# A change to a kernel

A Trainium2 kernel in raw Bass. Each change is traced through the code before it is run; then its result is given, and at the end why.

## The inputs

The reference program's inputs, by name, type and shape:

~~~text
L0_attn_hidden_states: float32 [1, 4096, 256]
L0_attn_position_embeddings: float32 [25, 256]
L0_attn_Wq: float32 [256, 256]
L0_attn_Wk: float32 [256, 256]
L0_attn_Wv: float32 [256, 256]
L0_attn_Wpost: float32 [256, 256]
L0_attn_Wrel: float32 [256, 256]
L0_attn_per_dim_scale: float32 [32]
L0_ffn_norm_weight: float32 [256]
L0_ffn_router_weight: float32 [8, 256]
L0_ffn_gate_up_weight: float32 [8, 1408, 256]
L0_ffn_down_weight: float32 [8, 256, 704]
L0_ffn_residual_alpha: float32 []
~~~

## The kernel

This version passes the check below. Parts that the changes do not touch are left out, as marked.

~~~python
from contextlib import ExitStack
import numpy as np
import concourse.bass as bass
from concourse import mybir
ALU = mybir.AluOpType
ACT = mybir.ActivationFunctionType
F32 = mybir.dt.float32
F32R = mybir.dt.float32r
I32 = mybir.dt.int32
AX_X = mybir.AxisListType.X
P = 128
T, D = 4096, 256
KD = D // P
H, DH = 8, 32
HM = 5
HC = P // DH
CHUNK, PAST = 12, 12
CTX = CHUNK + PAST
NPOS = CTX + 1
# ... lines 20 to 23 left out
GB = 9
GQ = GB * CHUNK
GK = GQ + PAST
NWIN = 3
NG = -(-(-(-T // CHUNK)) // GB)
# ... lines 29 to 33 left out
E, HID = 8, 704
TT = T // P
NB = (2 * T + E * (P - 1)) // P
NB_MIN = 2 * T // P
HALF = HID // 2
HCH = -(-HID // P)
HIDP = HCH * P
GU_COLS = KD * 2 * HID
WC = GU_COLS + HCH * D
NRING = 3
HI, LO = 0, 1
PASSES = ((HI, HI), (HI, LO), (LO, HI))
REST = HID - (HCH - 1) * P
NPC = 4
# ... lines 48 to 53 stand in the diff
TB = 8
# ... lines 55 to 72 stand in the diff
    c[:, C_ONE:C_ONE + P] = 1.0
    c[:, C_IOTA:C_IOTA + P] = p[None, :]
    blk = np.repeat(ORDER, CHUNK)
    before = blk[PAST:][None, :] - blk[:, None]
    c[:GK, C_MASK:C_MASK + GQ] = (before >= 0) & (before <= 1)
    c[:, C_TOK:C_TOK + TT] = P * np.arange(TT)[None, :] + p[:, None] + 1
    c[:, C_OOB] = OOB + 1 + p
    c[:, C_BLK:C_BLK + NB] = P * np.arange(NB)[None, :]
    c[:, C_EXP:C_EXP + E] = np.arange(E)[None, :]
    row = (blk + 1) * CHUNK + np.tile(np.arange(CHUNK), GB + 1)
    c[row, C_IN + np.arange(GK)] = 1.0
    c[np.arange(GK), C_OUT + np.roll(row, -PAST)] = 1.0
    key = np.arange(GK)
# ... lines 86 to 92 stand in the diff
            n = 4 * int(np.prod(shape[1:]))
            if at is None:
                at = cursor[0]
                cursor[0] += -(-n // 32) * 32
            return nc.alloc_sbuf_tensor_at(name, shape, dt, offset=at)
        def sem(name):
            return ctx.enter_context(nc.semaphore(name))
        psum = ctx.enter_context(nc.psum_tensor("psum", [P, 8, 512], F32))
        const = sb("const", [P, NC])
        att_w = sb("att_w", [P, 2, KD, D])
        WQ, WK = range(2)
        vp_w = sb("vp_w", [P, 2, 2, KD, D], F32R)
        WV, WP = range(2)
        rel_bd = sb("rel_bd", [P, KD, HC, NPOS])
        q_scale = sb("q_scale", [P, 8])
        gat_i = sb("gat_i", [P, NB], I32)
        sca_i = sb("sca_i", [P, NB], I32)
        slot_w = sb("slot_w", [P, NB])
        blk_slot = sb("blk_slot", [1, NB], I32)
# ... lines 112 to 133 stand in the diff
        sizes = dict(win=(NWIN + 1) * D, xnT=2 * KD * GK, qT=4 * KD * GQ, kT=4 * KD * GK, bd=2 * H * NPOS,
# ... lines 135 to 145 stand in the diff
        kT = at["kT"].rearrange("p (b k n) -> p b k n", b=4, k=KD)
        v1 = at["v1"].rearrange("p (b h n) -> p b h n", b=5, h=H)
        bd = at["bd"].rearrange("p (b n h) -> p b n h", b=2, h=H)
        spread = at["rep"].rearrange("p (b h n) -> p b h n", b=2, h=H)
        relT = at["relT"].rearrange("p (b k n) -> p b k n", b=2, k=KD)
        shifted = at["shb"].rearrange("p (b a n h) -> p b a n h", b=2, h=H, a=2)
        ex = at["ex"].rearrange("p (b h n) -> p b h n", b=2, h=H)
        o_sb = at["o"].rearrange("p (h n) -> p h n", h=H)
        res = at["res"].rearrange("p (b d) -> p b d", b=2)
        xv = sb("xv", [P, 2, KD, GK], F32R)
        oT_hi = sb("oT_hi", [P, KD, GK], F32R)
        oT_lo = sb("oT_lo", [P, KD, GK], F32R)
        xT = sb("xT", [P, 2, 2, KD, P], F32R, at=arena_at)
        hT = sb("hT", [P, 2, 2, HCH, P], F32R, at=arena_at + 4 * 4 * KD * P)
# ... lines 160 to 165 stand in the diff
        small = sb("small", [P, 8, TT])
        e8 = sb("e8", [P, 8, E])
        e8i = sb("e8i", [P, 3, E], I32)
        sl_i = sb("sl_i", [P, 4, TT], I32)
        al = sb("al", [P, 2])
        be = spare[0:1, 0:3, :].rearrange("p a n -> p (a n)")[:, 0:NB * E].rearrange("p (n e) -> p n e", e=E)
        bef = sb("bef", [1, 4, NB])
        rden = sb("rden", [P, H])
        tab = spare[:, 13, 0:3 * NB].rearrange("p (a n) -> p a n", n=NB)
# ... lines 175 to 187 stand in the diff
        s_vpw = sem("s_vpw")
        s_vph = sem("s_vph")
# ... lines 190 to 193 left out
        s_raw = [sem(f"s_raw{i}") for i in range(NST)]
        s_hi = sem("s_hi")
        s_spl = sem("s_spl")
        s_wst = [sem(f"s_wst{i}") for i in range(PCS)]
        s_w = sem("s_w")
        s_st = sem("s_st")
        s_rt = sem("s_rt")
# ... lines 201 to 210 stand in the diff
        s_ea = sem("s_ea")
        s_cnt = sem("s_cnt")
# ... lines 213 to 218 left out
        s_win = [sem(f"s_win{i}") for i in range(NWIN + 1)]
# ... lines 220 to 224 left out
        s_stok = sem("s_stok")
        s_t = sem("s_t")
        s_te = sem("s_te")
        s_q = sem("s_q")
# ... lines 229 to 239 left out
        s_ex = sem("s_ex")
# ... lines 241 to 253 left out
        s_g = [sem(f"s_g{i}") for i in range(NXG)]
        s_xt = sem("s_xt")
# ... lines 256 to 259 left out
        s_sg = sem("s_sg")
        s_h = sem("s_h")
# ... lines 262 to 268 left out
        TPS = 4
        S_R = TT // TPS + 1
        S_HOT = S_R + 5
        S_OH = S_R + 11
        NBAT = 2 * TT // TB
# ... lines 274 to 280 stand in the diff
            return min((g + 1) * GQ, T) - g * GQ
        def stores(g, b):
            return sum(i % 2 == b for i in range(g + 1))
# ... lines 284 to 296 stand in the diff
                eng.wait_ge(s_xn, t + 1)
            else:
                eng.wait_ge(s_xnd, t - XND + 1)
        def logit_tiles(s):
            return range(TPS * (s - 1), TPS * s) if 1 <= s and TPS * s <= TT else range(0)
# ... lines 302 to 314 stand in the diff
            while t0 < end:
                n = min(end, (t0 // P + 1) * P) - t0
                rows.append((t0 // P, t0 % P, t0 - (g * GQ - PAST), n))
                t0 += n
            return rows
        def windows(g):
            return sum(len(near_rows(i)) if i < NWIN else 1 for i in range(g + 1) if window(i) == window(g))
# ... lines 322 to 329 left out
        def _(sp):
            def load_part(i):
                first, last = PARTS[i]
                sp.dma_start(x_all[:, first:last, :], tile_rows(x, i)).then_inc(s_x[i], 16)
# ... lines 334 to 340 stand in the diff
            for i, w in enumerate((wv, wpost)):
                sp.dma_start(vp_raw[:, i, :, :], w.rearrange("(k p) e -> p k e", p=P)).then_inc(s_vpw, 16)
            load_part(2)
            sp.dma_start(pos_s[:, :, :], pos_t.rearrange("(k p) e -> p k e", p=P)).then_inc(s_rb, 16)
            sp.dma_start(wrel_s, wrel.rearrange("(k p) e -> p k e", p=P)).then_inc(s_rb, 16)
            sp.dma_start(rt_w[:, 0, :, :], router_t.rearrange("(k p) e -> p k e", p=P)).then_inc(s_small, 16)
            for k in range(KD):
                sp.dma_start(nwp[:, k:k + 1], norm_w[:, k * P:(k + 1) * P].rearrange("a p -> p a")).then_inc(s_small, 16)
            sp.dma_start(al[:, 0:1], alpha.to_broadcast([P, 1])).then_inc(s_small, 16)
            sp.wait_ge(s_ini, 6)
            for g in range(NWIN):
                for tile, first, row, n in near_rows(g):
                    sp.wait_ge(s_xn, tile + 1)
                    sp.dma_start(win[row:row + n, window(g), :], xn_all[first:first + n, tile, :]).then_inc(
# ... lines 355 to 357 left out
            def rows_stored(done, g):
                for i, (first, last) in enumerate(PARTS):
                    if max(g * GQ - PAST, 0) < last * P and (g + 1) * GQ > first * P:
                        sp.wait_ge(done[i], 16)
            def load_window(g):
                b = window(g)
                if b < NWIN:
                    sp.wait_ge(s_t, g - NWIN + 1)
# ... lines 366 to 372 stand in the diff
                sp.dma_start(xw[PAST:PAST + tokens(g), g % NXW, :], x[g * GQ:g * GQ + tokens(g), :]).then_inc(
                    s_xr[g % NXW], 16)
            def flat_out(g):
                sp.wait_ge(s_bde, g + 1)
                sp.dma_start(bd_d[g], bd[0:GQ, g % 2, :, :].rearrange("q n h -> q (n h)")).then_inc(s_bdw[g % 2], 16)
            def shift_in(g):
                b = g % 2
                sp.wait_ge(s_bdw[b], 16 * (g // 2 + 1))
                if g >= 2:
                    sp.wait_ge(s_rep, g - 1)
                src = bd_d[g].rearrange("(n c) f -> n (c f)", c=CHUNK)[:, 0:CHUNK * CTX * H].rearrange(
# ... lines 384 to 386 left out
                sp.dma_start(dst[0:r, 0:half], src[0:NODD, :, half:2 * half]).then_inc(s_band[b], 16)
                sp.dma_start(dst[0:r, half:2 * half], src[0:NODD, :, 0:half]).then_inc(s_band[b], 16)
                sp.dma_start(dst[r:GQ, :], src[NODD:GB]).then_inc(s_band[b], 16)
            def load_expert(e, i):
                sp.wait_ge(s_w, 1 + 16 * ((e - NRING) * LPE + i))
                half, cols = i // NPC, slice(i % NPC * PC, (i % NPC + 1) * PC)
                sp.dma_start(w_ring[:, e % NRING, half, cols].bitcast(F32), w_split[e, :, half, cols]).then_inc(s_w, 16)
            load_x(0)
            load_x(1)
            for s in range(NG + NSTEP):
# ... lines 397 to 402 left out
                if 5 <= s:
                    g = s - 5
                    sp.wait_ge(s_r2, g + 1)
                    sp.dma_start(out[g * GQ:g * GQ + tokens(g), :], res[PAST:PAST + tokens(g), g % 2, :]).then_inc(
# ... lines 407 to 409 left out
            sp.wait_ge(s_tab, 7)
            for i in range(PCS):
                sp.wait_ge(s_wst[i], 16 * split_stores(NSPL + i))
            for e in range(NRING, E):
                done = sp.value_load(first_blk[0:1, e - 2:e - 1], min_val=1, max_val=NB)
                sp.wait_ge(s_dn, done)
                for i in range(LPE):
                    load_expert(e, i)
            sp.wait_ge(s_w, 1 + 16 * (E - NRING) * LPE)
            for i in range(2):
# ... lines 420 to 428 stand in the diff
                pool.tensor_tensor(xw[0:GK, g % NXW, :], xw[0:GK, g % NXW, :], win[0:GK, window(g), :],
                                   ALU.add).then_inc(s_xs, 1)
            def split(n):
                e, cols = piece(n)
                hi, lo = w_ring[:, split_slot(e), HI, cols], w_ring[:, split_slot(e), LO, cols]
                pool.wait_ge(s_hi, n + 1)
                pool.tensor_tensor(lo, raw[:, n % NST, :], hi.bitcast(F32), ALU.subtract).then_inc(s_spl, 1)
                if e >= NRING:
                    pool.wait_ge(s_spl, n + 1)
                    pool.dma_start(w_split[e, :, :, cols], w_ring[:, split_slot(e), :, cols].bitcast(F32)).then_inc(
# ... lines 439 to 447 stand in the diff
            pool.memset(win[:, NWIN, :], 0.0).then_inc(s_ini, 1)
            pool.memset(v1[:, :, :, DH:HV], 1.0).then_inc(s_ini, 1)
            pool.memset(o_sb[:, :, :], 0.0).then_inc(s_ini, 1)
            pool.memset(spread[:, :, :, :], 0.0).then_inc(s_ini, 1)
            pool.memset(xw[:, :, :], 0.0).then_inc(s_ini, 1)
            pool.wait_ge(s_vph, 1)
            pool.tensor_tensor(vp_w[:, LO, :, :, :], vp_raw[:, :, :, :], vp_w[:, HI, :, :, :].bitcast(F32),
                               ALU.subtract).then_inc(s_vpl, 1)
# ... lines 456 to 462 stand in the diff
                if s < NG:
                    add_x(s)
                if 0 <= s - 3 < NG:
                    g = s - 3
                    pool.wait_ge(s_ex, g + 1)
# ... lines 468 to 477 stand in the diff
                pool.wait_ge(s_y, b + 1)
                pool.wait_ge(s_sc, 16 * b)
                pool.indirect_dma_start(
                    out=out, out_offset=bass.IndirectOffsetOnAxis(ap=sca_i[:, b:b + 1], axis=0),
                    in_=y[:, b % 2, :], in_offset=None, bounds_check=T - 1, oob_is_err=False,
# ... lines 483 to 494 left out
        def _(act):
            act.wait_ge(s_qs, 1)
            act.activation(q_scale[:, 3:4], q_scale[:, 2:3], ACT.Exp, scale=-1.0).then_inc(s_ea, 1)
            act.wait_ge(s_qs, 2)
            act.activation(q_scale[:, 5:6], q_scale[:, 4:5], ACT.Ln).then_inc(s_ea, 1)
            def deviation(i):
                first, last = CHUNKS[i]
                act.wait_ge(s_st, i + 1)
                act.activation(small[:, 0, first:last], small[:, 1, first:last], ACT.Sqrt).then_inc(s_sq, 1)
            def normalise(first, last):
                for t in range(first, last):
                    act.activation(xn_all[:, t, :], x_all[:, t, :], ACT.Identity, bias=small[:, 6, t:t + 1],
                                   scale=small[:, 2, t:t + 1]).then_inc(s_xn, 1)
            def store_xn(i):
                first, last = PARTS[i]
# ... lines 510 to 524 stand in the diff
            def normed_evac(t):
                act.wait_ge(s_nt, t + 1)
                if t >= 2:
                    act.wait_ge(s_lg, t - 1)
                act.activation(nrmT[:, t % 2, :, :], psum[:, 4, D:2 * D].rearrange("p (k n) -> p k n", k=KD),
# ... lines 530 to 544 stand in the diff
                deviation(i)
                act.wait_ge(s_nb, i + 1)
# ... lines 547 to 550 left out
            def round_x(b):
                act.wait_ge(s_xt, b + 1)
# ... lines 553 to 556 left out
                for k in range(KD):
                    ins = act.activation(xT[:, b % 2, HI, k, :], psum[:, x_bank(b), k * P:(k + 1) * P], ACT.Copy,
                                         scale=nwp[:, k:k + 1])
                ins.then_inc(s_xte, 1)
            def evac_x(g):
# ... lines 562 to 566 left out
                act.activation(xnT[:, g % 2, :, :], turned, ACT.Copy).then_inc(s_te, 1)
            def repeat(g):
# ... lines 569 to 573 left out
                act.activation(spread[0:GQ, g % 2, :, 0:CTX],
                               shifted[0:GQ, g % 2, :, :, :].rearrange("p a n h -> p h (a n)"), ACT.Copy).then_inc(s_rep, 1)
            act.wait_ge(s_qs, 3)
# ... lines 577 to 584 stand in the diff
                    deviation(2)
                if s == 3:
# ... lines 587 to 589 left out
                if s == S_R + 1:
                    act.wait_ge(s_ra, 1)
                    act.activation(tile8(2), tile8(1), ACT.Exp).then_inc(s_ea, 1)
                if 0 <= s - 3 < NG:
                    g = s - 3
                    act.wait_ge(s_s, g + 1)
                    sc = psum[0:GK, 0:HC, 0:KD * GQ]
                    act.activation(sc, sc, ACT.Tanh, scale=1.0 / SOFTCAP).then_inc(s_th, 1)
                    act.wait_ge(s_th, g + 1)
                    if g >= 2:
# ... lines 600 to 605 stand in the diff
                    repeat(s - 2)
                if s < NG:
# ... lines 608 to 610 left out
                    if s >= 5:
# ... lines 612 to 623 stand in the diff
                        act.wait_ge(s_s, s - 3)
# ... lines 625 to 630 stand in the diff
                        load_raw(n)
# ... lines 632 to 639 stand in the diff
            def silu(b):
                act.wait_ge(s_gt, b + 1)
# ... lines 642 to 648 stand in the diff
                    act.wait_ge(s_dn, b - 1)
# ... lines 650 to 657 left out
        def _(dve):
# ... lines 659 to 663 left out
            def row(i, shape):
# ... lines 665 to 670 stand in the diff
            dve.wait_ge(s_ea, 1)
# ... lines 672 to 683 left out
            dve.tensor_scalar(q_scale[:, 0:1], q_scale[:, 6:7], float(Q_SCALE), None, ALU.mult).then_inc(s_qs, 1)
# ... lines 685 to 695 left out
            def spread_of(i):
# ... lines 697 to 700 left out
                dve.scalar_tensor_tensor(out=small[:, 6, c], in0=mean[:, c], scalar=-1.0, in1=small[:, 2, c],
                                         op0=ALU.mult, op1=ALU.mult).then_inc(s_nb, 1)
            def token_scale():
# ... lines 704 to 707 left out
                dve.reciprocal(s_tok[:, :], small[:, 3, :]).then_inc(s_stok, 1)
# ... lines 709 to 711 left out
            def layernorm(t):
                dve.tensor_scalar(xn_all[:, t, :], x_all[:, t, :], mean[:, t:t + 1], small[:, 2, t:t + 1],
                                  ALU.subtract, ALU.mult).then_inc(s_xnd, 1)
            dve.wait_ge(s_small, 16 * 4)
            dve.tensor_tensor(rt_w[:, 1, :, :], rt_w[:, 0, :, :],
                              nwp[:, :].rearrange("p (k a) -> p k a", a=1).to_broadcast([P, KD, E]),
                              ALU.mult).then_inc(s_rtw, 1)
# ... lines 719 to 723 left out
            def routing():
                dve.wait_ge(s_lg, TT)
                dve.wait_ge(s_stok, 1)
# ... lines 727 to 779 left out
                dve.tensor_scalar(in_use[:, 0:1], e8i[0:1, 1, E - 1:E], 7, None, ALU.logical_shift_right).then_inc(s_tab, 1)
                dve.tensor_scalar(in_use[:, 1:2], e8i[0:1, 1, E - 1:E], 3, None, ALU.logical_shift_right).then_inc(s_tab, 1)
# ... lines 782 to 807 left out
                dve.tensor_scalar(blk_load[:, :], bef[:, 3, :], 16.0 * LPE, 1.0, ALU.mult, ALU.add).then_inc(s_tab, 1)
# ... lines 809 to 816 left out
                for j in range(NBAT):
# ... lines 818 to 825 left out
                    dve.tensor_tensor(ohb[j % 2][:, :, 0, :], ohb[j % 2][:, :, 0, :],
                                      per(const[:, C_TOK + t:C_TOK + t + TB], NB), ALU.mult).then_inc(s_oh, 1)
                yield
                dve.wait_ge(s_inv, 2 * TT)
# ... lines 830 to 833 left out
                link(dve.tensor_scalar(tab[:, 2, :], tab[:, 0, :], 0.0, const[:, C_OOB:C_OOB + 1], ALU.is_equal,
                                       ALU.mult))
# ... lines 836 to 838 left out
            def hidden(b):
                dve.wait_ge(s_up, b + 1)
# ... lines 841 to 850 stand in the diff
                    ins = dve.scalar_tensor_tensor(out=xT[:, b % 2, LO, k, :], in0=psum[:, x_bank(b), k * P:(k + 1) * P],
                                                   scalar=nwp[:, k:k + 1], in1=xT[:, b % 2, HI, k, :].bitcast(F32),
                                                   op0=ALU.mult, op1=ALU.subtract)
                ins.then_inc(s_xtl, 1)
            route = routing()
            def rest_v(g):
                dve.wait_ge(s_te, g + 1)
# ... lines 858 to 860 left out
            for s in range(NG + NSTEP):
# ... lines 862 to 867 left out
                if 0 <= s - 4 < NG:
# ... lines 869 to 871 left out
                    dve.reciprocal(rden[0:GQ, :], pv[:, :, DH:HV].rearrange("p h n -> p (h n)")).then_inc(s_rc, 1)
# ... lines 873 to 875 left out
                    dve.tensor_tensor(o_sb[0:GQ, :, :], pv[:, :, 0:DH],
                                      rden[0:GQ, :].rearrange("p (h n) -> p h n", n=1).to_broadcast([GQ, H, DH]),
                                      ALU.mult).then_inc(s_o, 1)
                if 0 <= s - 3 < NG:
                    g = s - 3
                    dve.wait_ge(s_ex, g + 1)
                    dve.tensor_tensor(ex[0:GK, g % 2, HM:H, :], ex[0:GK, g % 2, HM:H, :],
                                      mask.rearrange("p (a n) -> p a n", a=1).to_broadcast([GK, H - HM, GQ]),
                                      ALU.mult).then_inc(s_mkd, 1)
# ... lines 885 to 901 left out
                if 0 <= s - 2 < NG:
# ... lines 903 to 906 left out
                    dve.tensor_copy(relT[:, g % 2, :, :],
                                    psum[:, 3, 0:KD * GQ].rearrange("p (k n) -> p k n", k=KD)).then_inc(s_rte, 1)
                if s + 1 < NG:
                    rest_v(s + 1)
                if s < NG:
# ... lines 912 to 914 left out
                    dve.tensor_scalar(kT[:, s % 4, :, :], psum[:, 1, 0:KD * GK].rearrange("p (k n) -> p k n", k=KD),
                                      float(K_SCALE), None, ALU.mult).then_inc(s_ke, 1)
# ... lines 917 to 919 left out
                    dve.tensor_copy(bd[0:GQ, s % 2, :, :],
                                    psum[0:GQ, 5, D:D + H * NPOS].rearrange("p (h n) -> p n h", h=H)).then_inc(s_bde, 1)
# ... lines 922 to 932 left out
            def rest_h(b):
# ... lines 934 to 938 left out
                dve.tensor_copy(hT[REST:P, b % 2, HI, HCH - 1, :],
                                hT[REST:P, b % 2, LO, HCH - 1, :].bitcast(F32)).then_inc(s_htb, 1)
            def weigh(b):
# ... lines 942 to 944 left out
                dve.tensor_scalar(y[:, b % 2, :], psum[:, 6, 0:D], slot_w[:, b:b + 1], None, ALU.mult).then_inc(s_y, 1)
# ... lines 946 to 951 left out
        @block.tensor
# ... lines 953 to 958 stand in the diff
                    pe.wait_ge(s_nte, u + 1)
                    if u == 0:
                        pe.wait_ge(s_rtw, 1)
                    for k in range(KD):
                        ins = mm(psum[:, 4, u * E:(u + 1) * E], nrmT[:, u % 2, k, :], rt_w[:, 1, k, :], k == 0, k == KD - 1)
                    ins.then_inc(s_lg, 1)
# ... lines 965 to 971 stand in the diff
                hot = spare[:, 12, :]
                mm(psum[:, 4, 0:TT * E], tri, hot, True, True).then_inc(s_cnt, 1)
                mm(psum[:, 4, TT * E:2 * TT * E], ones, hot, True, True).then_inc(s_cnt, 1)
# ... lines 975 to 980 left out
            def turn(g):
                pe.wait_ge(s_win[window(g)], 16 * windows(g))
                if g:
                    pe.wait_ge(s_te, g)
                    pe.wait_ge(s_xvl, g)
# ... lines 986 to 992 stand in the diff
                pe.wait_ge(s_g[b % NXG], 16 * (b // NXG + 1))
# ... lines 994 to 997 left out
                    pe.wait_ge(s_ve, NG)
# ... lines 999 to 1005 stand in the diff
                slots[b] = pe.value_load(blk_slot[0:1, b:b + 1], min_val=0, max_val=NRING - 1)
                pe.wait_ge(s_xtl, b + 1)
                for j in (0, 1, 2, 3) if b else (2, 3, 0, 1):
                    if b and j == 0:
                        pe.wait_ge(s_sg, b)
                    if b and j == 2:
                        pe.wait_ge(s_h, b)
                    if not b and j == 2:
                        pe.wait_ge(s_ex, NG)
                    for k in range(KD):
                        for px, pw in PASSES:
                            first = (k * 2 * HID) + j * HALF
# ... lines 1018 to 1025 left out
            def turn_h(b):
                pe.wait_ge(s_h, b + 1)
                if b:
# ... lines 1029 to 1036 stand in the diff
                pe.wait_ge(s_htb, b + 1)
                if b:
                    pe.wait_ge(s_y, b)
                slot = slots[b] if b < NB_MIN else pe.value_load(blk_slot[0:1, b:b + 1], min_val=0, max_val=NRING - 1)
                for c in range(HCH):
                    for ph, pw in PASSES if c < HCH - 1 else PASSES[:2]:
                        first = GU_COLS + c * D
# ... lines 1044 to 1047 left out
            def values(g):
                pe.wait_ge(s_mkd, g + 1)
                pe.wait_ge(s_ve, g + 1)
                if g:
                    pe.wait_ge(s_ote, g)
                for h in (*range(HM, H), *range(HM)):
                    if h == 0:
                        pe.wait_ge(s_mk, g + 1)
                    head = HC * (h % KD) + h // KD
                    ins = mm(psum[0:GQ, 6, head * HV:(head + 1) * HV], ex[0:GK, g % 2, h, :], v1[0:GK, g % 5, head, :],
                             True, True)
                ins.then_inc(s_pv, 1)
# ... lines 1060 to 1068 left out
            def scores(g):
                if g:
                    pe.wait_ge(s_ex, g)
                pe.wait_ge(s_qe, min(g + 3, NG))
                pe.wait_ge(s_rte, g + 1)
                pe.wait_ge(s_te, min(g + 4, NG))
# ... lines 1075 to 1080 left out
                for k in range(KD):
                    for i in range(HC):
                        r = slice(DH * i, DH * (i + 1))
                        ins = mm(psum[0:GK, i, k * GQ:(k + 1) * GQ], kT[r, g % 4, k, :], qT[r, g % 4, k, :], False, k == KD - 1)
                ins.then_inc(s_s, 1)
            def turn_biases(g):
                pe.wait_ge(s_rep, g + 1)
# ... lines 1088 to 1121 stand in the diff
                    pe.wait_ge(s_bde, s)
                    pe.wait_ge(s_ve, s)
                pe.wait_ge(s_xvl, s + 1)
                for k in range(KD):
                    for px, pw in PASSES:
                        ins = mm(psum[0:GK, 5, 0:D], xv[:, px, k, :], vp_w[:, pw, WV, k, :],
                                 k == 0 and (px, pw) == PASSES[0], k == KD - 1 and (px, pw) == PASSES[-1])
                ins.then_inc(s_v, 1)
            def biases(s):
                pe.wait_ge(s_qe, s + 1)
                pe.wait_ge(s_ve, s + 1)
                for k in range(KD):
# ... lines 1134 to 1140 stand in the diff
                for k in range(KD):
                    ins = mm(psum[:, 3, m * NPOS:(m + 1) * NPOS], wrel_s[:, k, m * P:(m + 1) * P], pos_s[:, k, :],
# ... lines 1143 to 1147 left out
            for s in range(NG + NSTEP):
                if s == NG + 3:
                    pe.wait_ge(s_spl, NSPL - 1)
                    gate_up(0)
# ... lines 1152 to 1157 stand in the diff
                if lt:
                    logits(lt[0])
                if s == S_R:
                    logits(TT)
                if 0 <= s - 4 < NG:
# ... lines 1163 to 1170 stand in the diff
                    turn_out(s - 4)
                if 0 <= s - 2 < NG:
                    turn_biases(s - 2)
# ... lines 1174 to 1182 stand in the diff
                    pe.wait_ge(s_qs, 3 + KD * HC)
                if s < NG:
# ... lines 1185 to 1191 stand in the diff
            pe.wait_ge(s_spl, NSPL)
            blocks = pe.value_load(in_use[0:1, 0:1], min_val=NB_MIN, max_val=NB)
# ... lines 1194 to 1204 left out
def kernel(**inputs):
# ... lines 1206 to 1211 left out
    arrays = {
# ... lines 1213 to 1219 left out
        "dim_scale": np.ascontiguousarray(arr("L0_attn_per_dim_scale").reshape(DH, 1)),
        "norm_w": np.ascontiguousarray(arr("L0_ffn_norm_weight").reshape(1, D)),
        "router_t": turned(arr("L0_ffn_router_weight"), 1, 0),
        "w_raw": weights(arr("L0_ffn_gate_up_weight"), arr("L0_ffn_down_weight")),
        "alpha": np.ascontiguousarray(arr("L0_ffn_residual_alpha").reshape(1, 1)),
        "const": constants(),
# ... lines 1226 to 1233 stand in the diff
    program(nc, *args)
    r = _run(nc, [{"in_" + n: a for n, a in arrays.items()}], core_ids=[0])
    return r.results[0]["out"].reshape(1, T, D)
~~~

## The check

Each version is built for the chip and then run in the instruction-level simulator with its race detector on. The run must end, and the outputs must be finite and agree with the reference within bounds. A version can fail by a data race, a semaphore race, a deadlock, NaN or inf, wrong values, a read of memory that it has not written, or a refusal by the build. The simulator fills memory that was never written with NaN and refuses most reads of bytes that still belong to an earlier tile. The race detector takes semaphore waits and drains, with what follows from them, as order. Queue order serves between TensorE's matmuls and transposes, except in the row-tile case below; on another engine it does not order a compute instruction's write after an earlier compute instruction's read, whatever the distance. It also counts as data races, when nothing orders them, two engines on one PSUM bank and 32-partition quadrant, reads included; two matmuls from different row tiles of one tiling mode into one bank and quadrant; and two Pool instructions in which different Q7 cores both read or both write the same 16 partitions, the cores being counted from each operand's start partition. A wait on an engine's compute instruction covers its earlier compute instructions. Most reads of SBUF or PSUM bytes last written under another tensor's name are refused, padding included.

## Change 1, to the kernel above

~~~diff
--- before.py
+++ after.py
@@ -48,6 +48,7 @@
 PC = WC // NPC
 NST = 4
 NXG = 5
+DX = D + 1
 NXW = 7
 LPE = 2 * NPC
 PCS = 2 * NPC
@@ -55,18 +56,19 @@
 NSTEP = 5
 OOB = 2 * T
 ALPHA_LO, ALPHA_HI = -0.5, 2.0
-C_ID, C_TRI, C_ONE, C_IOTA = 0, P, 2 * P, 3 * P
-C_MASK = 4 * P
+C_TRI, C_ONE, C_IOTA = 0, P, 2 * P
+C_MASK = 3 * P
 C_TOK = C_MASK + GQ
 C_OOB = C_TOK + TT
 C_BLK = C_OOB + 1
 C_EXP = C_BLK + NB
-C_IN = C_EXP + E
+C_REP = C_EXP + E
+NC = C_REP + GK
+C_ID = NC
+C_IN = C_ID + P
 C_OUT = C_IN + GK
-C_REP = C_OUT + GK
-NC = C_REP + GK
 def constants():
-    c = np.zeros((P, NC), np.float32)
+    c = np.zeros((P, C_OUT + GK), np.float32)
     p = np.arange(P)
     c[:, C_ID:C_ID + P] = np.eye(P)
     c[:, C_TRI:C_TRI + P] = p[:, None] < p[None, :]
@@ -86,7 +88,7 @@
     c[:, C_REP:C_REP + GK] = (p % DH)[:, None] == (key // HK * CHUNK + key % CHUNK)[None, :]
     return c
 def program(nc, x, pos_t, wq, wk, wv, wpost, wrel, dim_scale, norm_w, router_t, w_raw, alpha, const_d,
-            xn_d, nrm_d, bd_d, w_split, out):
+            xn_d, bd_d, w_split, out):
     with ExitStack() as ctx:
         cursor = [-(-nc.sbuf_base // 32) * 32]
         def sb(name, shape, dt=F32, at=None):
@@ -112,22 +114,28 @@
         blk_load = sb("blk_load", [1, NB], I32)
         first_blk = sb("first_blk", [1, E], I32)
         in_use = sb("in_use", [1, 2], I32)
-        xg = sb("xg", [P, NXG, D])
-        ident = const[:, C_ID:C_ID + P]
+        xg_at = cursor[0]
+        xg = sb("xg", [P, NXG, DX])
         tri = const[:, C_TRI:C_TRI + P]
         ones = const[:, C_ONE:C_ONE + P]
         iota = const[:, C_IOTA:C_IOTA + P]
         mask = const[0:GK, C_MASK:C_MASK + GQ]
         keys_of = const[:, C_REP:C_REP + GK]
-        perm_in = const[0:GK, C_IN:C_IN + GK]
-        perm_out = const[0:GK, C_OUT:C_OUT + GK]
+        turns = sb("turns", [P, P + 2 * GK], F32R)
+        xg_m = sb("xg_m", [P, NXG, DX], F32R, at=xg_at)
+        ident_m = turns[:, 0:P]
+        perm_in = turns[0:GK, P:P + GK]
+        perm_out = turns[0:GK, P + GK:P + 2 * GK]
         ring_at = cursor[0]
         w_ring = sb("w_ring", [P, NRING, 2, WC], F32R)
         raw_at = cursor[0]
         raw = sb("raw", [P, NST, PC])
+        turns_raw = sb("turns_raw", [P, P + 2 * GK], at=raw_at + 4 * 2 * KD * D * 4)
         vp_raw = sb("vp_raw", [P, 2, KD, D], at=raw_at)
         xn_all = sb("xn_all", [P, TT, D], at=ring_at)
+        xn_m = sb("xn_m", [P, TT, D], F32R, at=ring_at)
         x_all = sb("x_all", [P, TT, D], at=ring_at + 2 * 2 * WC * 4)
+        spare_at = cursor[0]
         spare = sb("spare", [P, 15, D])
         def tile8(i):
             return spare[:, i, :].rearrange("p (t e) -> p t e", e=E)
@@ -135,11 +143,16 @@
                      shb=2 * H * CTX, rep=2 * H * DH, relT=2 * KD * GQ, v1=5 * H * HV, ex=2 * H * GQ, xw=NXW * D, o=D, res=2 * D)
         arena_at = cursor[0]
         arena = sb("arena", [P, sum(sizes.values())])
-        at, off = {}, 0
+        arena_m = sb("arena_m", [P, sum(sizes.values())], F32R, at=arena_at)
+        at, at_m, off = {}, {}, 0
         for name, n in sizes.items():
             at[name] = arena[:, off:off + n]
+            at_m[name] = arena_m[:, off:off + n]
             off += n
         win = at["win"].rearrange("p (b d) -> p b d", b=NWIN + 1)
+        win_m = at_m["win"].rearrange("p (b d) -> p b d", b=NWIN + 1)
+        o_m = at_m["o"].rearrange("p (h n) -> p h n", h=H)
+        spread_m = at_m["rep"].rearrange("p (b h n) -> p b h n", b=2, h=H)
         xw = at["xw"].rearrange("p (b d) -> p b d", b=NXW)
         xnT = at["xnT"].rearrange("p (b k n) -> p b k n", b=2, k=KD)
         qT = at["qT"].rearrange("p (b k n) -> p b k n", b=4, k=KD)
@@ -160,6 +173,7 @@
         assert 4 * KD * P + 4 * HCH * P <= sum(list(sizes.values())[:list(sizes).index("rep")])
         sg = spare[:, 0:6, :].rearrange("p t n -> p (t n)")[:, 0:2 * HID].rearrange("p (b n) -> p b n", b=2)
         hb = spare[:, 6:12, :].rearrange("p t n -> p (t n)")[:, 0:2 * HIDP].rearrange("p (b n) -> p b n", b=2)
+        hb_m = sb("hb_m", [P, 2, HIDP], F32R, at=spare_at + 6 * D * 4)
         y = spare[:, 12:14, :]
         mv = sb("mv", [P, TT, 2])
         st6 = spare[:, 13, 0:TT * 6].rearrange("p (t n) -> p t n", n=6)
@@ -175,13 +189,15 @@
         rt_w = sb("rt_w", [P, 2, KD, E])
         nwp = sb("nwp", [P, KD])
         s_tok = sb("s_tok", [P, TT])
-        wrel_s = xg[:, 0:2, :]
+        wrel_s = xg[:, 0:2, 0:D]
         pos_s = xg[:, 2, 0:KD * NPOS].rearrange("p (k n) -> p k n", k=KD)
         nrmT = spare[:, 8:10, :].rearrange("p a (k n) -> p a k n", k=KD)
         oh = spare[:, 0:8, :].rearrange("p (b a) n -> p b (a n)", b=2).rearrange("p b (t n) -> p b t n", n=P)
         ohb = [t.rearrange("p a n -> p (a n)")[:, 0:TB * 2 * NB].rearrange("p (t a n) -> p t a n", a=2, n=NB)
                for t in (spare[:, 8:13, :], xg)]
         s_const = sem("s_const")
+        s_turns = sem("s_turns")
+        s_tr = sem("s_tr")
         s_dim = sem("s_dim")
         s_small = sem("s_small")
         s_attw = sem("s_attw")
@@ -201,10 +217,9 @@
         s_sq = sem("s_sq")
         s_xn = sem("s_xn")
         s_xnd = sem("s_xnd")
-        s_nrm = sem("s_nrm")
         s_ra = sem("s_ra")
         s_xnst = [sem(f"s_xnst{i}") for i in range(5)]
-        s_nrmst = sem("s_nrmst")
+        s_sst = sem("s_sst")
         s_nt = sem("s_nt")
         s_nte = sem("s_nte")
         s_lg = sem("s_lg")
@@ -274,7 +289,6 @@
         XCH = TT // 4
         X0 = XCH // 2
         PARTS = [(0, X0), (X0, XCH)] + [(i * XCH, (i + 1) * XCH) for i in range(1, TT // XCH)]
-        NRT = 4
         def window(g):
             return g % NWIN if g < NG - 1 else NWIN
         def tokens(g):
@@ -284,13 +298,14 @@
         def piece(n):
             return E - 1 - n // NPC, slice(n % NPC * PC, (n % NPC + 1) * PC)
         def split_slot(e):
-            return e if e < NRING else e % 2
+            return e if e < NRING else 1 if e >= E - 2 else e % 2
+        def piece_under(n):
+            same = [m for m in range(n % NPC, n, NPC) if split_slot(piece(m)[0]) == split_slot(piece(n)[0])]
+            return same[-1] if same else None
         def split_stores(n):
             return sum(piece(m)[0] >= NRING for m in range(n % PCS, n, PCS))
         NSPL = E * NPC
         CHUNKS = [(0, X0), (X0, XCH), (XCH, 2 * XCH), (2 * XCH, TT)]
-        S_N = 3
-        NPS = 4
         XND = XCH
         def normalised(eng, t):
             if t < XND:
@@ -302,13 +317,13 @@
         def late_tiles(s):
             return range(XCH, 2 * XCH) if s == 1 else range(2 * XCH + 4 * (s - 3), 2 * XCH + 4 * (s - 2)) if 3 <= s <= 6 else ()
         def pieces(s):
-            n = s - 4 if s < 8 else s - 7 if s >= 11 else -1
+            n = s - 3
             return range(n, n + 1) if 0 <= n < NSPL else range(0)
         def x_bank(b):
             return {0: 4, 1: 5}.get(b, 7)
         def tile_rows(dram, i):
             first, last = PARTS[i]
-            return dram[first * P:last * P, :].rearrange("(t p) d -> p t d", p=P)
+            return dram[first * P:last * P, 0:D].rearrange("(t p) d -> p t d", p=P)
         def near_rows(g):
             t0 = g * GQ - PAST if g else 0
             end, rows = g * GQ + GQ, []
@@ -334,7 +349,8 @@
             load_part(0)
             for i in range(HC):
                 sp.dma_start(q_scale[DH * i:DH * (i + 1), 1:2], dim_scale).then_inc(s_dim, 16)
-            sp.dma_start(const[:, :], const_d).then_inc(s_const, 16)
+            sp.dma_start(turns_raw[:, :], const_d[:, C_ID:C_OUT + GK]).then_inc(s_tr, 16)
+            sp.dma_start(const[:, :], const_d[:, 0:NC]).then_inc(s_const, 16)
             load_part(1)
             for i, w in enumerate((wq, wk)):
                 sp.dma_start(att_w[:, i, :, :], w.rearrange("(k p) e -> p k e", p=P)).then_inc(s_attw, 16)
@@ -366,7 +382,7 @@
                     sp.wait_ge(s_xs, g - NWIN + 1)
                 rows_stored(s_xnst, g)
                 sp.dma_start(win[0:PAST + tokens(g), b, :],
-                             xn_d[g * GQ - PAST:g * GQ + tokens(g), :]).then_inc(s_win[b], 16)
+                             xn_d[g * GQ - PAST:g * GQ + tokens(g), 0:D]).then_inc(s_win[b], 16)
             def load_x(g):
                 if g >= NXW:
                     sp.wait_ge(s_r2, g - NXW + 1)
@@ -420,9 +436,6 @@
                 sp.wait_ge(s_out[i], 16 * stores(NG - 1, i))
         @block.gpsimd
         def _(pool):
-            def normed(t):
-                normalised(pool, t)
-                pool.tensor_scalar(x_all[:, t, :], xn_all[:, t, :], s_tok[:, t:t + 1], None, ALU.mult).then_inc(s_nrm, 1)
             def add_x(g):
                 pool.wait_ge(s_xr[g % NXW], 16 * (g // NXW + 1))
                 pool.wait_ge(s_win[window(g)], 16 * windows(g))
@@ -439,9 +452,9 @@
                         s_wst[n % PCS], 16)
             def gather(b):
                 if b >= NXG:
-                    pool.wait_ge(s_xt, b - NXG + 1)
+                    pool.wait_ge(s_h, b - NXG + 1)
                 pool.indirect_dma_start(
-                    out=xg[:, b % NXG, :], out_offset=None, in_=nrm_d,
+                    out=xg[:, b % NXG, :], out_offset=None, in_=xn_d,
                     in_offset=bass.IndirectOffsetOnAxis(ap=gat_i[:, b:b + 1], axis=0),
                     bounds_check=T - 1, oob_is_err=False).then_inc(s_g[b % NXG], 16)
             pool.memset(win[:, 0, :], 0.0).then_inc(s_ini, 1)
@@ -456,7 +469,9 @@
             for s in range(NG + 3):
                 if s == NG - 1:
                     pool.wait_ge(s_tab, 7)
-                    pool.wait_ge(s_nrmst, 16 * (TT // NRT))
+                    for i in range(len(PARTS)):
+                        pool.wait_ge(s_xnst[i], 16)
+                    pool.wait_ge(s_sst, 16)
                     pool.wait_ge(s_rel, 1)
                 if s >= NG - 1:
                     gather(s - (NG - 1))
@@ -468,10 +483,6 @@
                     pool.tensor_tensor(ex[0:GK, g % 2, 0:HM, :], ex[0:GK, g % 2, 0:HM, :],
                                        mask.rearrange("p (a n) -> p a n", a=1).to_broadcast([GK, HM, GQ]),
                                        ALU.mult).then_inc(s_mk, 1)
-                if s == S_N:
-                    pool.wait_ge(s_stok, 1)
-                for t in range(NPS * (s - S_N), min(NPS * (s - S_N + 1), TT)) if s >= S_N else ():
-                    normed(t)
                 for n in pieces(s):
                     split(n)
             def scatter(b):
@@ -510,15 +521,16 @@
                 normalised(act, min(last, XND) - 1)
                 normalised(act, last - 1)
                 act.dma_start(tile_rows(xn_d, i), xn_all[:, first:last, :]).then_inc(s_xnst[i], 16)
-            def store_normed(i):
-                act.wait_ge(s_nrm, (i + 1) * NRT)
-                act.dma_start(nrm_d[i * NRT * P:(i + 1) * NRT * P, :].rearrange("(t p) d -> p t d", p=P),
-                              x_all[:, i * NRT:(i + 1) * NRT, :]).then_inc(s_nrmst, 16)
+            def store_scale():
+                act.wait_ge(s_stok, 1)
+                act.dma_start(xn_d[:, D:D + 1].rearrange("(t p) a -> p (t a)", p=P), s_tok[:, :],
+                              allow_slow_non_contiguous=True).then_inc(s_sst, 16)
             def load_raw(n):
                 if n < NSPL:
                     e, cols = piece(n)
                     if n == 0:
                         act.wait_ge(s_vpl, 1)
+                        act.wait_ge(s_turns, 1)
                     if n >= NST:
                         act.wait_ge(s_spl, n - NST + 1)
                     act.dma_start(raw[:, n % NST, :], w_raw[e, :, cols]).then_inc(s_raw[n % NST], 16)
@@ -530,15 +542,15 @@
                                ACT.Copy).then_inc(s_nte, 1)
             def round_piece(n):
                 e, cols = piece(n)
-                if n == NPC:
+                if split_slot(e) == 0 and split_slot(piece(n - 1)[0]) != 0:
                     for i in range(len(PARTS)):
                         act.wait_ge(s_xnst[i], 16)
-                    act.wait_ge(s_nrm, TT)
                     act.wait_ge(s_nt, TT)
                 if e == 2:
-                    act.wait_ge(s_nrmst, 16 * (TT // NRT))
-                if n >= PCS:
-                    act.wait_ge(s_wst[n % PCS], 16 * split_stores(n))
+                    act.wait_ge(s_xnd, TT - XND)
+                under = piece_under(n)
+                if under is not None:
+                    act.wait_ge(s_wst[under % PCS], 16 * split_stores(under + PCS))
                 act.wait_ge(s_raw[n % NST], 16 * (n // NST + 1))
                 act.activation(w_ring[:, split_slot(e), HI, cols], raw[:, n % NST, :], ACT.Copy).then_inc(s_hi, 1)
             for i in range(2):
@@ -577,8 +589,6 @@
             evac_x(0)
             for s in range(NG + NSTEP):
                 lt = logit_tiles(s)
-                for n in pieces(s - 1):
-                    load_raw(n + NST)
                 for n in pieces(s):
                     round_piece(n)
                 if s == 1:
@@ -600,6 +610,8 @@
                         act.wait_ge(s_pv, g - 1)
                     act.activation(ex[0:GK, g % 2, :, :].rearrange("p (i h) n -> p i (h n)", i=HC), sc, ACT.Exp,
                                    scale=SOFTCAP).then_inc(s_ex, 1)
+                for n in pieces(s - 1):
+                    load_raw(n + NST)
                 if lt:
                     normed_evac(lt[0])
                 if 0 <= s - 2 < NG:
@@ -612,12 +624,10 @@
                         act.wait_ge(s_pv, s - 4)
                     act.activation(v1[0:GK, s % 5, :, 0:DH], psum[0:GK, 5, 0:D].rearrange("p (h n) -> p h n", h=H),
                                    ACT.Copy).then_inc(s_ve, 1)
-                if lt:
-                    normed_evac(lt[1])
                 if s + 1 < NG:
                     evac_x(s + 1)
                 if lt:
-                    normed_evac(lt[2])
+                    normed_evac(lt[1])
                 if s < NG:
                     act.wait_ge(s_q, s + 1)
                     if s >= 4:
@@ -625,6 +635,7 @@
                     act.activation(qT[:, s % 4, :, :], psum[:, 0, 0:KD * GQ].rearrange("p (k n) -> p k n", k=KD),
                                    ACT.Copy, scale=q_scale[:, 0:1]).then_inc(s_qe, 1)
                 if lt:
+                    normed_evac(lt[2])
                     normed_evac(lt[3])
                 if s == 0:
                     for n in range(NST):
@@ -632,8 +643,8 @@
                 for i in range(2, len(PARTS)):
                     if s == (2, 5, 7)[i - 2]:
                         store_xn(i)
-                if 0 <= s - S_N - 1 < TT // NRT:
-                    store_normed(s - S_N - 1)
+                if s == S_R:
+                    store_scale()
                 if s == NG:
                     act.wait_ge(s_xs, NG)
                     round_x(0)
@@ -642,7 +653,7 @@
                 if b >= 2:
                     act.wait_ge(s_h, b - 1)
                 act.activation(sg[:, b % 2, :].rearrange("p (a n) -> p a n", a=2), psum[:, 0:2, 0:HALF],
-                               ACT.Silu).then_inc(s_sg, 1)
+                               ACT.Silu, scale=xg[:, b % NXG, D:D + 1]).then_inc(s_sg, 1)
             def round_h(b):
                 act.wait_ge(s_ht, b + 1)
                 if b >= 2:
@@ -665,6 +676,8 @@
                 return small[:, i, :].rearrange("p (t a) -> p t a", a=1).to_broadcast(shape)
             S8 = [P, TT, E]
             link(dve.memset(rel_bd[:, :, :, :], 0.0))
+            dve.wait_ge(s_tr, 16)
+            dve.tensor_copy(turns[:, :], turns_raw[:, :]).then_inc(s_turns, 1)
             dve.wait_ge(s_dim, 16 * HC)
             link(dve.tensor_scalar(q_scale[:, 6:7], q_scale[:, 1:2], -1.0, None, ALU.mult))
             dve.tensor_tensor(q_scale[:, 2:3], q_scale[:, 1:2], q_scale[:, 6:7], ALU.max).then_inc(s_qs, 1)
@@ -841,10 +854,13 @@
                 dve.wait_ge(s_sg, b + 1)
                 if b >= 2:
                     dve.wait_ge(s_ht, b - 1)
-                dve.tensor_tensor(hb[:, b % 2, 0:HID].rearrange("p (a n) -> p a n", a=2), psum[:, 2:4, 0:HALF],
-                                  sg[:, b % 2, :].rearrange("p (a n) -> p a n", a=2), ALU.mult)
-                dve.tensor_tensor(hb[:, b % 2, HID:HIDP], psum[:, 3, HALF - REST:HALF], sg[:, b % 2, HID - REST:HID],
-                                  ALU.mult).then_inc(s_h, 1)
+                scale = xg[:, b % NXG, D:D + 1]
+                dve.scalar_tensor_tensor(out=hb[:, b % 2, 0:HID].rearrange("p (a n) -> p a n", a=2),
+                                         in0=psum[:, 2:4, 0:HALF], scalar=scale,
+                                         in1=sg[:, b % 2, :].rearrange("p (a n) -> p a n", a=2),
+                                         op0=ALU.mult, op1=ALU.mult)
+                dve.scalar_tensor_tensor(out=hb[:, b % 2, HID:HIDP], in0=psum[:, 3, HALF - REST:HALF], scalar=scale,
+                                         in1=sg[:, b % 2, HID - REST:HID], op0=ALU.mult, op1=ALU.mult).then_inc(s_h, 1)
             def rest_x(b):
                 dve.wait_ge(s_xte, b + 1)
                 for k in range(KD):
@@ -953,6 +969,8 @@
         def _(pe):
             def mm(out_ap, lhs, rhs, first, last):
                 return pe.matmul(out_ap, lhs, rhs, start=first, stop=last)
+            def moved(out_ap):
+                return out_ap.bitcast(F32R)
             def logits(t):
                 if t >= 1:
                     u = t - 1
@@ -965,7 +983,7 @@
                 if t < TT:
                     normalised(pe, t)
                     for k in range(KD):
-                        ins = pe.transpose(psum[:, 4, D + k * P:D + (k + 1) * P], xn_all[:, t, k * P:(k + 1) * P], ident)
+                        ins = pe.transpose(moved(psum[:, 4, D + k * P:D + (k + 1) * P]), xn_m[:, t, k * P:(k + 1) * P], ident_m)
                     ins.then_inc(s_nt, 1)
             def count():
                 pe.wait_ge(s_cnt, 1)
@@ -986,7 +1004,7 @@
                 if g >= 4:
                     pe.wait_ge(s_ex, g - 3)
                 for k in range(KD):
-                    ins = pe.matmul(psum[:, 2, k * GK:(k + 1) * GK], win[0:GK, window(g), k * P:(k + 1) * P], perm_in,
+                    ins = pe.matmul(moved(psum[:, 2, k * GK:(k + 1) * GK]), win_m[0:GK, window(g), k * P:(k + 1) * P], perm_in,
                                     start=True, stop=True, is_transpose=True)
                 ins.then_inc(s_t, 1)
             def turn_x(b):
@@ -999,7 +1017,8 @@
                 if b == 2:
                     pe.wait_ge(s_r2, NG)
                 for k in range(KD):
-                    ins = pe.transpose(psum[:, x_bank(b), k * P:(k + 1) * P], xg[:, b % NXG, k * P:(k + 1) * P], ident)
+                    ins = pe.transpose(moved(psum[:, x_bank(b), k * P:(k + 1) * P]), xg_m[:, b % NXG, k * P:(k + 1) * P],
+                                       ident_m)
                 ins.then_inc(s_xt, 1)
             slots = [None] * NB
             def gate_up(b):
@@ -1029,8 +1048,8 @@
                     pe.wait_ge(s_hta, b)
                     pe.wait_ge(s_htb, b)
                 for c in range(HCH):
-                    ins = pe.transpose(psum[:, 4 + c // 3, (c % 3) * P:(c % 3 + 1) * P], hb[:, b % 2, c * P:(c + 1) * P],
-                                       ident)
+                    ins = pe.transpose(moved(psum[:, 4 + c // 3, (c % 3) * P:(c % 3 + 1) * P]),
+                                       hb_m[:, b % 2, c * P:(c + 1) * P], ident_m)
                 ins.then_inc(s_ht, 1)
             def down(b):
                 pe.wait_ge(s_hta, b + 1)
@@ -1088,34 +1107,38 @@
                 if g:
                     pe.wait_ge(s_ex, g)
                 for k in range(KD):
-                    ins = pe.transpose(psum[:, 3, k * GQ:(k + 1) * GQ],
-                                       spread[0:GQ, g % 2, HC * k:HC * (k + 1), :].rearrange("p h n -> p (h n)"),
-                                       ident[0:GQ, 0:GQ])
+                    ins = pe.transpose(moved(psum[:, 3, k * GQ:(k + 1) * GQ]),
+                                       spread_m[0:GQ, g % 2, HC * k:HC * (k + 1), :].rearrange("p h n -> p (h n)"),
+                                       ident_m[0:GQ, 0:GQ])
                 ins.then_inc(s_rt2, 1)
             def turn_out(g):
                 pe.wait_ge(s_o, g + 1)
                 for k in range(KD):
-                    ins = pe.matmul(psum[:, 6, k * GK:(k + 1) * GK],
-                                    o_sb[0:GK, HC * k:HC * (k + 1), :].rearrange("p h n -> p (h n)"), perm_out,
+                    ins = pe.matmul(moved(psum[:, 6, k * GK:(k + 1) * GK]),
+                                    o_m[0:GK, HC * k:HC * (k + 1), :].rearrange("p h n -> p (h n)"), perm_out,
                                     start=True, stop=True, is_transpose=True)
                 ins.then_inc(s_ot, 1)
-            def queries_keys(s):
-                src = xnT[:, s % 2, :, :]
+            def queries(s):
                 pe.wait_ge(s_te, s + 1)
                 if s:
                     pe.wait_ge(s_qe, s)
+                if s >= 3:
+                    pe.wait_ge(s_ex, s - 2)
+                for m in range(KD):
+                    for k in range(KD):
+                        ins = mm(psum[:, 0, m * GQ:(m + 1) * GQ], att_w[:, WQ, k, m * P:(m + 1) * P],
+                                 xnT[:, s % 2, k, PAST:GK], k == 0, k == KD - 1)
+                ins.then_inc(s_q, 1)
+            def keys(s):
+                pe.wait_ge(s_te, s + 1)
+                if s:
                     pe.wait_ge(s_ke, s)
                 if s >= 3:
                     pe.wait_ge(s_ex, s - 2)
                 for m in range(KD):
                     for k in range(KD):
-                        ins = mm(psum[:, 0, m * GQ:(m + 1) * GQ], att_w[:, WQ, k, m * P:(m + 1) * P],
-                                 src[:, k, PAST:GK], k == 0, k == KD - 1)
-                ins.then_inc(s_q, 1)
-                for m in range(KD):
-                    for k in range(KD):
                         ins = mm(psum[:, 1, m * GK:(m + 1) * GK], att_w[:, WK, k, m * P:(m + 1) * P],
-                                 src[:, k, :], k == 0, k == KD - 1)
+                                 xnT[:, s % 2, k, :], k == 0, k == KD - 1)
                 ins.then_inc(s_k, 1)
             def rows_v(s):
                 if s:
@@ -1134,7 +1157,7 @@
                     ins = mm(psum[0:GQ, 5, D + k * HC * NPOS:D + (k + 1) * HC * NPOS], qT[:, s % 4, k, :],
                              rel_bd[:, k, :, :].rearrange("p h n -> p (h n)"), True, True)
                 ins.then_inc(s_bd, 1)
-            pe.wait_ge(s_const, 16)
+            pe.wait_ge(s_turns, 1)
             turn(0)
             pe.wait_ge(s_rb, 32)
             for m in range(KD):
@@ -1152,6 +1175,8 @@
                 if s == S_HOT:
                     count()
                 tables(s - S_OH - 1)
+                if s == 3:
+                    pe.wait_ge(s_const, 16)
                 if 0 <= s - 3 < NG:
                     scores(s - 3)
                 lt = logit_tiles(s)
@@ -1163,8 +1188,6 @@
                     values(s - 4)
                 if s < NG:
                     rows_v(s)
-                if lt:
-                    logits(lt[1])
                 if 0 <= s - 5 < NG:
                     project(s - 5)
                 if 0 <= s - 4 < NG:
@@ -1174,9 +1197,13 @@
                 if s + 1 < NG:
                     turn(s + 1)
                 if lt:
+                    logits(lt[1])
+                if s < NG:
+                    queries(s)
+                if lt:
                     logits(lt[2])
                 if s < NG:
-                    queries_keys(s)
+                    keys(s)
                 if lt:
                     logits(lt[3])
                 if s == 0:
@@ -1185,7 +1212,6 @@
                     biases(s)
                 if s == NG:
                     pe.wait_ge(s_tab, 7)
-                    pe.wait_ge(s_nrmst, 16 * (TT // NRT))
                     turn_x(0)
                 if s == NG + 3:
                     turn_x(1)
@@ -1226,8 +1252,7 @@
     }
     nc = _bacc.Bacc("TRN2", target_bir_lowering=False, num_devices=1)
     args = [nc.dram_tensor("in_" + n, a.shape, mybir.dt.from_np(a.dtype), kind="ExternalInput").ap() for n, a in arrays.items()]
-    args.append(nc.dram_tensor("xn_d", (T, D), F32, kind="Internal").ap())
-    args.append(nc.dram_tensor("nrm_d", (T, D), F32, kind="Internal").ap())
+    args.append(nc.dram_tensor("xn_d", (T, DX), F32, kind="Internal").ap())
     args.append(nc.dram_tensor("bd_d", (NG, GQ, NPOS * H), F32, kind="Internal").ap())
     args.append(nc.dram_tensor("w_split", (E, P, 2, WC), F32, kind="Internal").ap())
     args.append(nc.dram_tensor("out", (T, D), F32, kind="ExternalOutput").ap())
~~~

### Trace

1. Hunks in order.
 - Constants: DX = 257. The const table is split into [0, NC) and a tail holding C_ID, C_IN, C_OUT. `nrm_d` is dropped.
 - SBUF: `xg` becomes [P,5,257]. `turns` (F32R), `xg_m` at xg_at, `turns_raw` over raw, `xn_m` at ring_at, `arena_m` at arena_at with views `win_m`, `o_m`, `spread_m`, and `hb_m` over spare.
 - Semaphores: s_turns, s_tr, s_sst are added; s_nrm, s_nrmst go.
 - Split schedule: new `split_slot`, `piece_under`, and pieces at n = s-3.
 - SP: loads `turns_raw`, then the shorter const; xn_d is read in columns 0:D.
 - Pool: `normed` is removed, gather reads xn_d, waits s_h, and its guards change.
 - ACT: `store_scale`, new waits in `round_piece`, load_raw moved, evacuations reordered, Silu scale from xg.
 - DVE: copy into `turns`; `hidden` uses scalar_tensor_tensor.
 - PE: every transpose reads F32R tensors and writes a bitcast PSUM; `queries` and `keys` are split; s_const is waited on at s = 3; s_nrmst is dropped.
 - DRAM: xn_d is (T, 257).

2. Layout of `turns_raw`. GK = 9*12+12 = 120, so a row is 128+240 = 368 words, 1472 B. Its offset is 4*2*KD*D*4 = 16384 B from raw_at, so it ends at 17856. WC = 2816+1536 = 4352, PC = 1088, and raw is 4*1088*4 = 17408 B. The last 448 B therefore lie in `spare`, row 0. Could something overwrite them before DVE copies? Raw piece 3 covers 13056 to 17408, and load_raw(0) has `act.wait_ge(s_turns, 1)`. Routing uses of spare row 0 come behind `dve.wait_ge(s_lg, TT)`, which follows PE's wait on s_turns. vp_raw ends at 4096 B. The overlap is ordered. `turns_raw` is written and read under its own name.

3. Space. const loses 368 words and `turns` gains 368. xg gains 20 B, 5120 to 5140, rounded to 5152. Growth is 32 B. The aliases take an `at`, so they move no cursor.

4. Split ring. Slots for e = 7..0 are 1,1,1,0,1,2,1,0. Slot 1 is bytes 34816 to 69632. xn_all has 32768 B in slot 0, and x_all starts at 69632, slot 2. So n = 0 at s = 3 touches neither. n = 12 (e = 4) is the first slot-0 piece, at s = 15, and waits all s_xnst and s_nt = 32. n = 4 has under = 0 and waits s_wst[0] for split_stores(8) = 1 store, 16. For n = 12, no earlier slot-0 piece exists. n = 16 (e = 3) has under = 8, s_wst[0], split_stores(16) = 2 stores, 32. n = 20 (e = 2) waits s_xnd = 24 before slot 2. Those counts hold.

5. load_raw(n+4) for n of s-1 waits s_spl ≥ n+1, and Pool split n ran in step s-1, after round_piece n at s-1. No circular wait appears: Pool at s-1 also needs s_ex of g = s-4, which ACT issues before.

6. Gather and scale. The store writes columns 0:D, `store_scale` writes column D; Pool waits all five s_xnst and s_sst = 16 before gather(0). Row length is 257 in both xn_d and xg. Reuse waits `s_h, b - NXG + 1`: DVE's last read of the scale in hidden(b-5) carries that increment, and DVE had waited s_sg, so ACT's read is covered, as is the transposition by the chain s_xt to gate_up. The second `ohb` buffer needs 8*142 = 1136 words of 1285. The Silu scale and the DVE scalar are [P,1] operands; in `hidden` only in0 is in PSUM, as the VectorE one-PSUM-tensor rule requires, the pointer scalar not counting. Whether gat_i ever names a row out of bounds is in left-out lines.

7. Removed waits. The s_nrmst wait before turn_x(0) guarded nrm_d; turn_x still waits s_g. PE now waits for s_const only at s = 3; before that it reads `turns`, behind s_turns. `tri` and `ones` are used at S_HOT = 14, behind it. The mask multiplies on Pool follow s_ex, which follows s_s, issued after the s_const wait.

8. `queries` waits s_te, s_qe and s_ex; `keys` waits s_te, s_ke and s_ex. These are the old waits divided by bank 0 and bank 1. At s = 5 both need s_ex ≥ 3, produced by ACT from s_s of g = 2, issued at the head of the same PE step.

9. New names read by PE. For each, who wrote those bytes, and under which name?
 - `ident_m`, `perm_in`, `perm_out`: slices of `turns`, written by `dve.tensor_copy(turns[:, :], ...)`. Same name.
 - `win_m`: from `arena_m = sb("arena_m", ..., at=arena_at)`. The writers of window 0 before `turn(0)` are `pool.memset(win[:, 0, :], 0.0)` and SP's `sp.dma_start(win[row:row + n, window(g), :], ...)`. `win` is a view of `arena`. No printed line writes `win_m`.
 - `xn_m`: `sb("xn_m", ..., at=ring_at)`. Writers are `act.activation(xn_all[:, t, :], ...)` and `dve.tensor_scalar(xn_all[:, t, :], ...)`, name xn_all.
 - `xg_m`: written by the gather into `xg`.
 - `hb_m`: written in `hidden` as `hb`, a view of `spare`.
 - `spread_m`, `o_m`: written under `arena`.
 These are separate allocations, not bitcasts of one tensor. `w_ring[...].bitcast(F32)` and `moved()` stay under one name; the six reads above do not.

10. Does the check tolerate this? It says most reads of bytes last written under another tensor's name are refused. Following the first one: PE waits s_turns, calls `turn(0)`, waits s_win[0] ≥ 16*windows(0), then issues the matmul on `win_m[0:GK, 0, 0:P]`. Partitions 0 to 119 of those bytes carry data last written as `arena`. The read is named `arena_m`. Nothing on any schedule writes arena_m first. The refusal comes at the first transposition, before any logit, gather or output.

11. Could something refuse it earlier? Transposes write the input dtype uncast, and `moved` gives the F32R output for F32R input. Whether the builder demands a rounding producer for F32R operands is something the Trainium skill does not say; the aliases carry no writer of their own, so this stays a smaller risk of a build refusal. DVE's F32 to F32R copy resembles the existing F32R writes.

12. Weighing. Waits and slots traced above hold, with the spill of turns_raw into spare ordered. The certain fault is the naming: `turn(0)` reads `arena_m` over bytes written as `arena`, and `xn_m`, `spread_m`, `o_m`, `xg_m`, `hb_m` would repeat it. The forecast is a refused read in the simulator at the first window transpose.

Verdict before the run: it reads memory that it has not written, or goes out of bounds (chance of passing: 13 in 100).

### Result

The version passed the check. It also gave the right result on a Trainium2 chip.

## Why change 1 passed

A near version failed with a data race:

~~~text
RaceCondition: Single-core race (core 0)
WRITE(w_ring_64) without proper synchronization with prior op READ(w_ring_64) that updates s_wst0 to 16, but this WRITE only waited on s_wst0 >= 0. The prior op is SDMA packets on SWDGE queue 0 (qPoolDynamic) engines 0,1,2,3,4,5,6,7,8,9,10,11,12,13,14,15 (#0 on engine 0).
Prior Instruction I-847 :  PL DMACopy wait:S[s_spl]>=1 out=[dt.float32@w_split_set+7798784:[[4352, 256], [1, 1], [1, 1088]]] in=[dt.float32@w_ring_64_set+8704:[[26112, 128], [4352, 2], [1, 1088]]] queue=qPoolDynamic mode=Copy oob_is_err=True cce_op=AluOpType.bypass single_packet=False ant_dge_precooked=False  update:S[s_wst0]+=16
[cut]
~~~

From that version to this one:

~~~diff
--- before.py
+++ after.py
@@ -49,5 +49,5 @@
 NST = 4
 NXG = 5
-DX = D + 4
+DX = D + 1
 NXW = 7
 LPE = 2 * NPC
@@ -300,4 +300,7 @@
         def split_slot(e):
             return e if e < NRING else 1 if e >= E - 2 else e % 2
+        def piece_under(n):
+            same = [m for m in range(n % NPC, n, NPC) if split_slot(piece(m)[0]) == split_slot(piece(n)[0])]
+            return same[-1] if same else None
         def split_stores(n):
             return sum(piece(m)[0] >= NRING for m in range(n % PCS, n, PCS))
@@ -546,6 +549,7 @@
                 if e == 2:
                     act.wait_ge(s_xnd, TT - XND)
-                if n >= PCS:
-                    act.wait_ge(s_wst[n % PCS], 16 * split_stores(n))
+                under = piece_under(n)
+                if under is not None:
+                    act.wait_ge(s_wst[under % PCS], 16 * split_stores(under + PCS))
                 act.wait_ge(s_raw[n % NST], 16 * (n // NST + 1))
                 act.activation(w_ring[:, split_slot(e), HI, cols], raw[:, n % NST, :], ACT.Copy).then_inc(s_hi, 1)
~~~

The easiest place to break was the split ring. The new `split_slot` sends experts 7, 6, 5 to slot 1, then 4, 3, 2, 1, 0 to 0, 1, 2, 1, 0. Piece 4 (expert 6) therefore overwrites piece 0's bytes after 4 pieces, not after PCS = 8.

The near version waited for a store only under `if n >= PCS`, so piece 4 had no wait on any s_wst. Its message fits: `w_split` offset 7798784 is 7 * 128 * 8704, expert 7, and ring offset 8704 is slot 1, so the read is the store of piece 0. The unnamed WRITE is likely `round_piece(4)`.

`piece_under(4)` is 0, and the wait becomes s_wst[0] >= 16 * split_stores(8) = 16. Piece 8 lies over 4 and waits s_wst[4] >= 16; 16 over 8, s_wst[0] >= 32; 24 over 16, s_wst[0] >= 48; 28 over 12, s_wst[4] >= 32. Pieces 12 and 20 have none under them. In the older kernel, `e % 2` above the ring kept every reuse 8 or 16 pieces apart, on the same s_wst index, which protected the old wait.

The rule comes from the message and the check: a DMA's read must be known complete, by a semaphore wait or what follows from waits and drains, before a compute instruction overwrites its bytes. The Trainium skill's DMA page likewise takes only the full count of 16 as completion. The near version on a chip: not run.

The trace in hindsight. Step 9 names the writers and the allocations rightly; step 10 went wrong in what it drew from them, and step 12 and the verdict repeat it. Step 10 says "The refusal comes at the first transposition". It took the check's sentence on another tensor's name as covering every raw alias made with `alloc_sbuf_tensor_at`, and step 12 called the fault certain. The run accepted these reads, so the sentence does not reach them here; it says most reads, and its exact limit is not printed.

The printed code did show that the data was sound: `arena_m`, `xn_m` and `xg_m` have the same base, row strides and 4-byte elements as their writers' tensors, `hb_m` has those of the view `hb`, and PE waits on s_win, `normalised`, s_g and s_h before reading. What called for a possible refusal, not a certain one, is that the check says most such reads are refused.

Step 4 reached the right line for piece 4 and its counts hold, but it skipped piece 8, whose wait moved to s_wst[4], and pieces 24 and 28. It never asked what the old wait would have missed. Step 11 left the F32R operands as a risk; the build and the chip accepted them.

To carry over. When a change alters which slot a piece uses, recompute for every piece which earlier piece it overwrites and check that its wait names that piece's completion semaphore and count, or that the completion follows from other waits and drains. A PE transpose's read of its data through an alias of a raw allocation is not by itself a certain refusal: the check says that most reads under another tensor's name are refused, not all.
